# Second layernorm's normalisation of each tile moved from the scalar engine to the vector engine, with Pool's root chain shortened to match

A Trainium2 kernel in raw Bass, reviewed for correctness before it was run.

## The reference

~~~python
import numpy as np
import jax
import jax.numpy as jnp
def _softmax(x, axis=-1):
    return jax.nn.softmax(x, axis=axis)
def _gelu(x):
    return jax.nn.gelu(x, approximate=True)
def _silu(x):
    return jax.nn.silu(x)
def _sigmoid(x):
    return jax.nn.sigmoid(x)
def _layernorm(x, axis=-1, eps=1e-05):
    m = jnp.mean(x, axis=axis, keepdims=True)
    v = jnp.var(x, axis=axis, keepdims=True)
    return (x - m) / jnp.sqrt(v + eps)
def _scatter_add(tgt, idx, src, axis=0):
    return tgt.at[idx].add(src)
def _segment_sum(src, seg, n):
    return jax.ops.segment_sum(src, seg, n)
kernel_name = 'mk_flamingo_gated_d1_seqx_r4_039264'
def setup_inputs(seed: int=0):
    np.random.seed(seed)
    _w = jnp.asarray
    def _rec_inputs():
        import jax
        import jax.numpy as jnp
        _rk = jax.random.key(seed)
        x = -0.000125 + 0.9999 * jax.random.normal(jax.random.fold_in(_rk, 1), (4, 512, 512), jnp.float32)
        _lenS = 512 - jax.random.randint(jax.random.fold_in(_rk, 7), (4,), 0, max(1, 512 // 4) + 1, jnp.int32)
        _lenS2 = 512 - jax.random.randint(jax.random.fold_in(_rk, 8), (4,), 0, max(1, 512 // 4) + 1, jnp.int32)
        itok_BxS_13_99985 = jax.random.randint(jax.random.fold_in(_rk, 11), (4, 512), 13, 99986, jnp.int32)
        _ctx_2048P = jax.random.normal(jax.random.fold_in(_rk, 12), (4, 16, 512), jnp.float32)
        _ctx_2048c = jax.random.dirichlet(jax.random.fold_in(_rk, 512), 0.3 * jnp.ones((16,), jnp.float32), (4, 512))
        _ctx_2048t = jnp.einsum('bsk,bkd->bsd', _ctx_2048c, _ctx_2048P)
        _ctx_2048t = _ctx_2048t * jax.lax.rsqrt(jnp.mean(jnp.square(_ctx_2048t)) + 1e-12) * 0.953939
        ctx_2048 = 6.82029e-06 + 0.0200006 * (_ctx_2048t + 0.3 * jax.random.normal(jax.random.fold_in(_rk, 612), (4, 512, 512), jnp.float32))
        _g = jax.random.normal(jax.random.fold_in(_rk, 9001), (2, 1), jnp.float32)
        _g = jnp.sign(_g) * jnp.maximum(jnp.abs(_g), 1.0) + (_g == 0) * 1.0
        g_xattn = _g[0]
        g_ffn = _g[1]
        return (x, itok_BxS_13_99985, ctx_2048, g_xattn, g_ffn)
    x, itok_BxS_13_99985, ctx_2048, g_xattn, g_ffn = _rec_inputs()
    def _L0_xattn_setup():
        import jax, jax.numpy as jnp
        import numpy as np
        B, S, D = (4, 1024, 512)
        E = 4
        F = 2048 // E
        VOCAB = 25000
        key = jax.random.key(seed)
        k1, k2, k3, k4, k5 = jax.random.split(key, 5)
        hidden_states = jax.random.normal(k1, (B, S, D), dtype=jnp.float32)
        token_ids = jax.random.randint(k2, (B, S), 0, VOCAB, dtype=jnp.int64)
        Wg = jax.random.normal(k3, (E, F, D), dtype=jnp.float32) * 0.02
        Wu = jax.random.normal(k4, (E, F, D), dtype=jnp.float32) * 0.02
        Wd = jax.random.normal(k5, (E, D, F), dtype=jnp.float32) * 0.02
        return {'hidden_states': hidden_states, 'token_ids': token_ids, 'Wg': Wg, 'Wu': Wu, 'Wd': Wd}
    _L0_xattn_all = _L0_xattn_setup()
    _L0_xattn_in = {k: v for k, v in _L0_xattn_all.items() if k in ()}
    del _L0_xattn_all
    def _L0_ffn_setup():
        import jax, jax.numpy as jnp
        import numpy as np
        B, S, D, E, R, TOP_K = (4, 1024, 512, 6, 16, 2)
        key = jax.random.key(seed)
        ks = jax.random.split(key, 9)
        scale = 0.02
        return {'x': jax.random.normal(ks[0], (B, S, D), dtype=jnp.float32), 'W_base': jax.random.normal(ks[1], (D, D), dtype=jnp.float32) * scale, 'b_base': jax.random.normal(ks[2], (D,), dtype=jnp.float32) * scale, 'A_s': jax.random.normal(ks[3], (D, R), dtype=jnp.float32) * scale, 'B_s': jax.random.normal(ks[4], (R, D), dtype=jnp.float32) * scale, 'A_r': jax.random.normal(ks[5], (E, D, R), dtype=jnp.float32) * scale, 'B_r': jax.random.normal(ks[6], (E, R, D), dtype=jnp.float32) * scale, 'W_router': jax.random.normal(ks[7], (D, E), dtype=jnp.float32) * scale, 'b_router': jax.random.normal(ks[8], (E,), dtype=jnp.float32) * scale}
    _L0_ffn_all = _L0_ffn_setup()
    _L0_ffn_in = {k: v for k, v in _L0_ffn_all.items() if k in ('W_base', 'b_base', 'A_s', 'B_s', 'A_r', 'B_r', 'W_router', 'b_router')}
    del _L0_ffn_all
    return {'x': x, 'itok_BxS_13_99985': itok_BxS_13_99985, 'ctx_2048': ctx_2048, 'g_xattn': g_xattn, 'g_ffn': g_ffn, 'L0_ffn_W_base': _L0_ffn_in['W_base'], 'L0_ffn_b_base': _L0_ffn_in['b_base'], 'L0_ffn_A_s': _L0_ffn_in['A_s'], 'L0_ffn_B_s': _L0_ffn_in['B_s'], 'L0_ffn_A_r': _L0_ffn_in['A_r'], 'L0_ffn_B_r': _L0_ffn_in['B_r'], 'L0_ffn_W_router': _L0_ffn_in['W_router'], 'L0_ffn_b_router': _L0_ffn_in['b_router']}
def reference(x, itok_BxS_13_99985, ctx_2048, g_xattn, g_ffn, L0_ffn_W_base, L0_ffn_b_base, L0_ffn_A_s, L0_ffn_B_s, L0_ffn_A_r, L0_ffn_B_r, L0_ffn_W_router, L0_ffn_b_router):
    import jax
    import jax.numpy as jnp
    def _L0_xattn_ref(hidden_states, token_ids, Wg, Wu, Wd):
        import jax, jax.numpy as jnp
        import numpy as np
        B, S, D = (4, 1024, 512)
        E = 4
        F = 2048 // E
        VOCAB = 25000
        tokens_per_expert = VOCAB // E
        tid = jnp.clip(token_ids, 0, VOCAB - 1)
        expert_ids = jnp.minimum(tid // tokens_per_expert, E - 1)
        out = jnp.zeros_like(hidden_states)
        for e in range(E):
            g = jax.nn.silu(jnp.einsum('bsd,fd->bsf', hidden_states, Wg[e]))
            u = jnp.einsum('bsd,fd->bsf', hidden_states, Wu[e])
            y = jnp.einsum('bsf,df->bsd', g * u, Wd[e])
            out = jnp.where((expert_ids == e)[..., None], y, out)
        return out
    def _L0_ffn_ref(x, W_base, b_base, A_s, B_s, A_r, B_r, W_router, b_router):
        import jax, jax.numpy as jnp
        import numpy as np
        B, S, D, E, R, TOP_K = (4, 1024, 512, 6, 16, 2)
        base_out = jax.lax.stop_gradient(jnp.einsum('bsd,df->bsf', x, W_base) + b_base)
        shared_out = jnp.einsum('bsr,rf->bsf', jnp.einsum('bsd,dr->bsr', x, A_s), B_s)
        gates = jax.nn.softmax(jnp.einsum('bsd,de->bse', x, W_router) + b_router, axis=-1)
        topk_w, topk_i = jax.lax.top_k(gates, TOP_K)
        w_per_e = jnp.sum(topk_w[..., None] * jax.nn.one_hot(topk_i, E, dtype=x.dtype), axis=2)
        h = jnp.einsum('bsd,edr->bser', x, A_r)
        hw = h * w_per_e[..., None]
        routed_out = jnp.einsum('bser,erf->bsf', hw, B_r)
        return base_out + shared_out + routed_out
    x = x + jnp.tanh(g_xattn[0]) * _L0_xattn_ref(_layernorm(x, axis=-1), itok_BxS_13_99985, ctx_2048, ctx_2048, ctx_2048)
    x = x + jnp.tanh(g_ffn[0]) * _L0_ffn_ref(_layernorm(x, axis=-1), L0_ffn_W_base, L0_ffn_b_base, L0_ffn_A_s, L0_ffn_B_s, L0_ffn_A_r, L0_ffn_B_r, L0_ffn_W_router, L0_ffn_b_router)
    return x
_drawn_inputs = setup_inputs
def setup_inputs(seed=0):
    import zlib
    import numpy as np
    out = dict(_drawn_inputs(seed))
    spreads = {}
    factors = {'L0_ffn_b_base': 3.289,
     'L0_ffn_A_r': 5.225,
     'L0_ffn_B_r': 5.196,
     'L0_ffn_W_router': 6.275,
     'L0_ffn_b_router': 8.0}
    for name, (base, spread) in spreads.items():
        noise = np.random.default_rng([zlib.crc32(name.encode()), seed]).standard_normal(out[name].shape)
        drawn = base * np.exp(spread * noise) if base else spread * noise
        out[name] = jnp.asarray(drawn.astype(out[name].dtype))
    for name, factor in factors.items():
        out[name] = (out[name] * factor).astype(out[name].dtype)
    return out
~~~

## The kernel before

This version passed the check below.

Parts that the change does not touch are left out, as marked.

~~~python
from contextlib import ExitStack
import concourse.bass as bass
from concourse import mybir
ALU = mybir.AluOpType
ACT = mybir.ActivationFunctionType
AX = mybir.AxisListType
F32 = mybir.dt.float32
F32R = mybir.dt.float32r
F16 = mybir.dt.float16
BF16 = mybir.dt.bfloat16
I32 = mybir.dt.int32
P = 128
VOCAB = 25000
EPS = 1e-5
TOP_K = 2
WARM_UP = 29
WARM_BETWEEN = 5
EXTRA_AT = 8
def build_block(nc, x, ids, ct, gates, w_ffn, w_up, b_router, out):
    N, D = x.shape
    S = ct.shape[0]
    KC = D // P
    TILES = N // P
    EXTRAS = S - 1
    ITEMS = TILES + EXTRAS
    TPP = N // P
    PER_EXPERT = VOCAB // S
    E = b_router.shape[0]
    LORA = w_up.shape[0] - 1
    R = LORA // (E + 1)
    WN = w_ffn.shape[1]
    NA = (WN // 2 + 1) // 2 * 2
    NB = WN - NA
    BB = D - NA
    HR = BB + LORA
    assert NA <= 512 and NB <= 512 and LORA + 1 <= P and ITEMS == 19 and TILES == 16
    def tile_position(t):
        return t if t < EXTRA_AT else t + EXTRAS
    with ExitStack() as ctx:
        def sb(name, shape, dt=F32):
            return ctx.enter_context(nc.sbuf_tensor(name, shape, dt))
        def bank(name):
            return ctx.enter_context(nc.psum_tensor(name, [P, 512], F32))
        def sem(name):
            return ctx.enter_context(nc.semaphore(name))
        xg = sb("xg", [P, ITEMS * D])
        ct_split = sb("ct_split", [P, S * KC * 2 * D], F32R)
        ct_stage = sb("ct_stage", [P, S, KC, D])
        w_split = sb("w_split", [P, KC * 2 * WN], F16)
        up_split = sb("up_split", [LORA + 1, 2, D], F32R)
        w_stage = ct_stage[:, 0:2].rearrange("p s k n -> p (s k n)")[:, 0:KC * WN]
        up_stage = ct_stage[0:LORA + 1, 2, 0, :]
        h = sb("h", [P, D])
        scaled = [sb(f"scaled{turn}", [P, D]) for turn in range(3)]
        h2 = sb("h2", [P, D])
        centre = sb("centre", [P, 1])
        hT = sb("hT", [P, 2, D], F32R)
        silu = sb("silu", [P, D])
        act = sb("act", [P, D])
        actT = sb("actT", [P, 2, D], F32R)
        hT_1 = sb("hT_1", [P, 2, D], F32R)
        hTs = (hT, hT_1)
        h_split = [sb(f"h_split{slot}", [P, 2 * D], F16) for slot in range(2)]
        hT_half = [sb(f"hT_half{slot}", [P, 2 * KC, P], F16) for slot in range(2)]
        h2_split = [sb(f"h2_split{turn}", [P, 2 * D], F16) for turn in range(3)]
        h2T = [sb(f"h2T{turn}", [P, 2 * KC, P], F16) for turn in range(3)]
        hw = sb("hw", [P, LORA + 1])
        hwT = sb("hwT", [LORA + 1, 2, P], F32R)
        bn = sb("bn", [P, 6])
        stats = sb("stats", [P, 2])
        rstd = sb("rstd", [P, 1])
        var_eps = sb("var_eps", [P, 1])
        minus_half = sb("minus_half", [P, 1])
        gathered_mark = sb("gathered_mark", [P, 1])
        w_squares = sb("w_squares", [P, 1])
        w_total = sb("w_total", [P, 1])
        w_power = sb("w_power", [P, 4], I32)
# ... lines 78 to 97 left out
        slot_tile = sb("slot_tile", [P, TPP], I32)
        tile_starts = sb("tile_starts", [P, TILES - 1])
        begun = sb("begun", [P, EXTRAS, TILES - 1])
        item_tile = sb("item_tile", [P, ITEMS])
        in_item = sb("in_item", [P, TPP, ITEMS])
# ... lines 103 to 146 left out
        consts_ready = sem("consts_ready")
        pool_step = sem("pool_step")
        dve_step = sem("dve_step")
        gates_ready = sem("gates_ready")
# ... lines 151 to 163 left out
        y_done, x2_ready = sem("y_done"), sem("x2_ready")
        stats2_ready, rstd2_ready, h2_ready = sem("stats2_ready"), sem("rstd2_ready"), sem("h2_ready")
        h2_hi_ready, h2_lo_ready = sem("h2_hi_ready"), sem("h2_lo_ready")
        h2T_landed = [sem(f"h2T_landed{turn}") for turn in range(3)]
        w_squared, w_totalled, w_scale_ready = sem("w_squared"), sem("w_totalled"), sem("w_scale_ready")
# ... lines 169 to 178 left out
        LATE_KEY = S - 1
        DVE_ONEHOTS = TPP - 5
# ... lines 181 to 185 left out
        CONSTS = 13
        SUMMED = TILES - 2
# ... lines 188 to 190 left out
        H_POWER = 10
        DMA_FROM = 3
        W_LOAD_AT = 3
        W_SQUARE_AT = W_LOAD_AT + KC + 1
        W_SCALE_AT = W_SQUARE_AT + 1
        W_SPLIT_AT = W_SCALE_AT + 1
        W_TOP = 14
        S_TOTAL, S_INVERSE, S_W = 0, 1, 2
        def scale_of(which):
            return w_scale[:, which:which + 1].bitcast(F32)
        def cols(tensor, position, width=D):
            return tensor[:, bass.ds(position * width, width)]
        @block.sync
        def _(sp):
# ... lines 205 to 211 left out
            for q in range(DMA_FROM, ITEMS):
                sp.wait_ge(h_lo_ready, q - DMA_FROM + 1)
                sp.dma_start_transpose(hT_half[q % 2][:], h_split[q % 2][:]).then_inc(hT_landed[q % 2], 16)
            for l in range(TILES):
                sp.wait_ge(h2_lo_ready, l + 1)
                sp.dma_start_transpose(h2T[l % 3][:], h2_split[l % 3][:]).then_inc(h2T_landed[l % 3], 16)
            sp.wait_ge(x2_stored, 16 * SUMMED)
            for turn in range(3):
                sp.wait_ge(added[turn], 16 * len(range(turn, SUMMED, 3)))
            sp.wait_ge(out_stored, 16 * (TILES - SUMMED))
        @block.gpsimd
        def _(pool):
            nc.gpsimd.memset(before[:], 1.0).then_inc(pool_step, 1)
            nc.gpsimd.memset(scan_keep[:], 1.0).then_inc(pool_step, 1)
            nc.gpsimd.iota(iota_row[:], [[1, P]], base=0, channel_multiplier=0,
                           allow_small_or_imprecise_dtypes=True).then_inc(consts_ready, 1)
            nc.gpsimd.iota(partition_no[:], [[1, 1]], base=0, channel_multiplier=1,
                           allow_small_or_imprecise_dtypes=True).then_inc(consts_ready, 1)
            nc.gpsimd.iota(token_no[:], [[1, TPP]], base=0, channel_multiplier=TPP,
                           allow_small_or_imprecise_dtypes=True).then_inc(consts_ready, 1)
            nc.gpsimd.iota(tile_starts[:], [[P, TILES - 1]], base=P, channel_multiplier=0,
                           allow_small_or_imprecise_dtypes=True).then_inc(consts_ready, 1)
            nc.gpsimd.iota(item_tile[:, 0:EXTRA_AT], [[1, EXTRA_AT]], base=0, channel_multiplier=0,
                           allow_small_or_imprecise_dtypes=True).then_inc(consts_ready, 1)
            nc.gpsimd.iota(item_tile[:, EXTRA_AT + EXTRAS:], [[1, TILES - EXTRA_AT]], base=EXTRA_AT,
                           channel_multiplier=0,
                           allow_small_or_imprecise_dtypes=True).then_inc(consts_ready, 1)
            nc.gpsimd.iota(extra_key[:], [[1, EXTRAS]], base=1, channel_multiplier=0,
                           allow_small_or_imprecise_dtypes=True).then_inc(consts_ready, 1)
            nc.gpsimd.memset(ident[:], 0.0).then_inc(pool_step, 1)
            nc.gpsimd.memset(pair_least[:], 0.0).then_inc(pool_step, 1)
            pool.wait_ge(pool_step, 2)
            nc.gpsimd.affine_select(out=before[:], in_=before[:], compare_op=ALU.is_gt, fill=0.0,
                                    base=0, pattern=[[1, P]], channel_multiplier=-1
                                    ).then_inc(consts_ready, 1)
            keep = scan_keep[:].rearrange("p (s c) -> p s c", c=TPP)
            nc.gpsimd.affine_select(out=keep, in_=keep, compare_op=ALU.is_gt, fill=0.0, base=0,
                                    pattern=[[0, S], [1, TPP]], channel_multiplier=0
                                    ).then_inc(consts_ready, 1)
            pool.wait_ge(pool_step, 4)
            nc.gpsimd.affine_select(out=ident[:], in_=ident[:], compare_op=ALU.not_equal, fill=1.0,
                                    base=0, pattern=[[-1, P]], channel_multiplier=1
                                    ).then_inc(consts_ready, 1)
            nc.gpsimd.affine_select(out=pair_least[:], in_=pair_least[:], compare_op=ALU.is_ge,
                                    fill=-1.5e-38, base=0, pattern=[[-1, E], [1, E]],
                                    channel_multiplier=0).then_inc(consts_ready, 1)
            nc.gpsimd.memset(minus_half[:], -0.5).then_inc(consts_ready, 1)
            nc.gpsimd.memset(ones_f32[:], 1.0).then_inc(consts_ready, 1)
            pool.wait_ge(consts_ready, CONSTS)
            def root(n, done, step, divisor=1.0):
                nc.gpsimd.tensor_scalar(var_eps[:], stats[:, 1:2], EPS, divisor, ALU.add, ALU.mult
                                        ).then_inc(pool_step, 1)
                pool.wait_ge(pool_step, step)
                nc.gpsimd.tensor_tensor(rstd[:], var_eps[:], minus_half[:], ALU.pow).then_inc(done, 1)
                pool.wait_ge(done, n + 1)
            AHEAD = 4
            def gather(q):
                nc.gpsimd.indirect_dma_start(
                    cols(xg, q), None, x, bass.IndirectOffsetOnAxis(row_index[:, q:q + 1], 0)
                ).then_inc(x_landed[q], 16)
            def ct_lo(half):
                pool.wait_ge(ct_hi_ready, 2 * (S - 1) + half + 1)
                stage, hi, lo = ct_half(S - 1, half)
                if half:
                    pool.wait_ge(ct_lo_ready, S - 1)
                ins = nc.gpsimd.tensor_tensor(lo, stage, hi.bitcast(F32), ALU.subtract)
                if half:
                    ins.then_inc(ct_lo_ready, 1)
            pool.wait_ge(slot_lo_ready, 1)
            for c in range(DVE_ONEHOTS, TPP):
                nc.gpsimd.tensor_scalar(lo_onehot[:, c, :], iota_row[:], slot_lo[:, c:c + 1], None,
                                        ALU.is_equal).then_inc(pool_onehots_ready, 1)
            pool.wait_ge(rows_ready, 1)
            gather(0)
            gather(1)
            nc.gpsimd.memset(gathered_mark[:], 0.0).then_inc(first_gathered, 1)
            for q in range(2, AHEAD):
                gather(q)
            def store_x2(t):
                pool.wait_ge(x2_ready, target_done(t))
                q = tile_position(t)
                nc.gpsimd.indirect_dma_start(
                    out, bass.IndirectOffsetOnAxis(row_index[:, q:q + 1], 0), cols(xg, q), None
                ).then_inc(x2_stored, 16)
            next_gather, next_store = AHEAD, 0
            for n in range(ITEMS):
                pool.wait_ge(stats_ready, n + 1)
                root(n, rstd_ready, 4 + n + 1, 1.0 if n < DMA_FROM else 2.0 ** (-2 * H_POWER))
                if n == 1:
                    ct_lo(0)
                    ct_lo(1)
                else:
                    for q in range(next_gather, min(ITEMS, next_gather + (2 if n >= DMA_FROM else 1))):
                        gather(q)
                        next_gather = q + 1
                for t in range(next_store, min(SUMMED, next_store + 3)):
                    if target_done(t) <= n - 4:
                        store_x2(t)
                        next_store = t + 1
            def centred_root(n, step):
                nc.gpsimd.tensor_scalar(var_eps[:], stats[:, 1:2], EPS, 2.0 ** (-2 * H2_POWER), ALU.add, ALU.mult
                                        ).then_inc(pool_step, 1)
                pool.wait_ge(pool_step, step)
                if n:
                    pool.wait_ge(h2_ready, n)
                nc.gpsimd.tensor_tensor(rstd[:], var_eps[:], minus_half[:], ALU.pow).then_inc(pool_step, 1)
                pool.wait_ge(pool_step, step + 1)
                nc.gpsimd.tensor_scalar(centre[:], stats[:, 0:1], -1.0, rstd[:], ALU.mult, ALU.mult
                                        ).then_inc(rstd2_ready, 1)
                pool.wait_ge(rstd2_ready, n + 1)
            def tile_root(n):
                pool.wait_ge(stats2_ready, n + 1)
                centred_root(n, 4 + ITEMS + 2 * n + 1)
            def add_scaled(t):
                pool.wait_ge(scaled_ready, 2 * (t + 1))
                q = tile_position(t)
                nc.gpsimd.indirect_dma_start(
                    out, bass.IndirectOffsetOnAxis(row_index[:, q:q + 1], 0), scaled[t % 3][:], None,
                    compute_op=ALU.add).then_inc(added[t % 3], 16)
            tile_root(0)
            for n in (1, 2, 3):
                for t in range(next_store, min(SUMMED, next_store + 2)):
                    store_x2(t)
                    next_store = t + 1
                tile_root(n)
            for t in range(next_store, SUMMED):
                store_x2(t)
            for n in range(4, TILES + 3):
                if n < TILES:
                    tile_root(n)
                if n == 5:
                    pool.wait_ge(x2_stored, 16 * SUMMED)
                if 0 <= n - 5 < SUMMED:
                    add_scaled(n - 5)
            for t in range(SUMMED, TILES):
                pool.wait_ge(last_rows_ready, 2 * (t - SUMMED + 1))
                q = tile_position(t)
                nc.gpsimd.indirect_dma_start(
                    out, bass.IndirectOffsetOnAxis(row_index[:, q:q + 1], 0), cols(xg, q), None
                ).then_inc(out_stored, 16)
        @block.scalar
        def _(act_e):
            act_e.wait_ge(gates_loaded, 16)
            nc.scalar.activation(gates_t[:], gates_raw[:], ACT.Tanh).then_inc(gates_ready, 1)
            nc.scalar.preload_act_table(ACT.Silu)
            def ct_hi(s, half):
                act_e.wait_ge(ct_loaded[s], 16)
                stage, hi, lo = ct_half(s, half)
                nc.scalar.activation(hi, stage, ACT.Copy).then_inc(ct_hi_ready, 1)
            def w_hi(k):
                nc.scalar.activation(w_split[:, bass.ds(k * 2 * WN, WN)], cols(w_stage, k, WN), ACT.Copy,
                                     scale=scale_of(S_W)).then_inc(w_hi_ready, 1)
            def hT_hi(q, to=hT):
                act_e.wait_ge(hT_done, q + 1)
                nc.scalar.activation(to[:, 0], hT_ps[:], ACT.Copy).then_inc(hT_hi_ready, 1)
            def silu_of(q, bank=z_ps):
                act_e.wait_ge(z_done, q + 1)
                nc.scalar.activation(silu[:], bank[:], ACT.Silu).then_inc(silu_ready, 1)
            def actT_hi(q):
                act_e.wait_ge(actT_done, q + 1)
                nc.scalar.activation(actT[:, 0], actT_ps[:], ACT.Copy).then_inc(actT_hi_ready, 1)
            def landings_of(q):
                return len(range(q % 2 if q % 2 >= DMA_FROM else DMA_FROM + (q - DMA_FROM) % 2, q + 1, 2))
            def h_hi(q):
                act_e.wait_ge(h_ready, q + 1)
                if q >= DMA_FROM + 2:
                    act_e.wait_ge(hT_landed[q % 2], 16 * landings_of(q - 2))
                nc.scalar.activation(h_split[q % 2][:, 0:D], h[:], ACT.Copy).then_inc(h_hi_ready, 1)
            def widen(q):
                act_e.wait_ge(hT_landed[q % 2], 16 * landings_of(q))
                nc.scalar.activation(hTs[q % 2][:].rearrange("p a n -> p (a n)"),
                                     hT_half[q % 2][:].rearrange("p b t -> p (b t)"), ACT.Copy,
                                     scale=2.0 ** -H_POWER).then_inc(hT_ready, 1)
            def load_w(k):
                act_e.dma_start(cols(w_stage, k, WN), w_ffn[k * P:(k + 1) * P, :]).then_inc(w_loaded[k], 16)
            def h2_norm(l):
                act_e.wait_ge(rstd2_ready, l + 1)
                if l:
                    act_e.wait_ge(h2_lo_ready, l)
                nc.scalar.activation(h2[:], cols(xg, tile_position(l)), ACT.Identity, bias=centre[:], scale=rstd[:]
                                     ).then_inc(h2_ready, 1)
            def h2_hi(l):
                act_e.wait_ge(h2_ready, l + 1)
                nc.scalar.activation(h2_split[l % 3][:, 0:D], h2[:], ACT.Copy).then_inc(h2_hi_ready, 1)
            def expo(l):
                act_e.wait_ge(max_ready, l + 1)
                nc.scalar.activation(expd[:], logits[:], ACT.Exp, bias=neg_max[:],
                                     accum_out=exp_sum[:]).then_inc(exp_ready, 1)
            def hwT_hi(l):
                act_e.wait_ge(hwT_done, l + 1)
                nc.scalar.activation(hwT[:, 0], hwT_ps[0:LORA + 1, 0:P], ACT.Copy).then_inc(hwT_hi_ready, 1)
            def scale_a(t):
                act_e.wait_ge(up_done, t + 1)
                if t >= 3:
                    act_e.wait_ge(added[t % 3], 16 * (t // 3))
                nc.scalar.activation(scaled[t % 3][:, 0:NA], ffn_a[t % 3][:, 0:NA], ACT.Copy, scale=up_gate[:]
                                     ).then_inc(scaled_ready, 1)
            def scale_b(t):
                nc.scalar.activation(scaled[t % 3][:, NA:D], ffn_b[t % 3][:, 0:BB], ACT.Copy, scale=up_gate[:]
                                     ).then_inc(scaled_ready, 1)
            for s in range(LATE_KEY):
                ct_hi(s, 0)
                ct_hi(s, 1)
            hT_hi(0)
            ct_hi(LATE_KEY, 0)
            ct_hi(LATE_KEY, 1)
            hT_hi(1, to=hT_1)
            silu_of(0)
            actT_hi(0)
            silu_of(1, z_1_ps)
            hT_hi(2)
            actT_hi(1)
            h_hi(3)
            h_hi(4)
            silu_of(2)
            widen(3)
            actT_hi(2)
            for q in range(3, ITEMS):
                if q + 2 < ITEMS:
                    h_hi(q + 2)
                if q + 1 < ITEMS:
                    widen(q + 1)
                if q >= ITEMS - 2:
                    h2_norm(q - ITEMS + 2)
                silu_of(q)
                if q == ITEMS - 1:
                    nc.scalar.preload_act_table(ACT.Exp)
                if q >= ITEMS - 2:
                    h2_hi(q - ITEMS + 2)
                if q == W_SQUARE_AT:
                    for k in range(KC):
                        act_e.wait_ge(w_loaded[k], 16)
                    nc.scalar.activation(w_split[:].bitcast(BF16)[:, 0:KC * WN], w_stage, ACT.Square,
                                         accum_out=w_squares[:]).then_inc(w_squared, 1)
                if W_SPLIT_AT <= q < W_SPLIT_AT + KC:
                    if q == W_SPLIT_AT:
                        act_e.wait_ge(w_scale_ready, 1)
                    w_hi(q - W_SPLIT_AT)
                if q == W_SPLIT_AT + KC:
                    act_e.wait_ge(up_loaded, 16)
                    nc.scalar.activation(up_split[:, 0], up_stage, ACT.Copy).then_inc(w_hi_ready, 1)
                actT_hi(q)
                if W_LOAD_AT <= q < W_LOAD_AT + KC:
                    if q == W_LOAD_AT:
                        act_e.wait_ge(ct_lo_ready, 3)
                    load_w(q - W_LOAD_AT)
                if q == W_LOAD_AT + KC:
                    act_e.dma_start(up_stage, w_up).then_inc(up_loaded, 16)
            h2_norm(2)
            h2_hi(2)
            for l in range(1, TILES):
                expo(l - 1)
                if l + 2 < TILES:
                    h2_norm(l + 2)
                    h2_hi(l + 2)
                if l >= 2:
                    scale_a(l - 2)
                    scale_b(l - 2)
                hwT_hi(l - 1)
            expo(TILES - 1)
            hwT_hi(TILES - 1)
        @block.tensor
        def _(pe):
            pe.wait_ge(consts_ready, CONSTS)
            pe.wait_ge(totals_ready, 1)
            nc.tensor.matmul(sort_ps[:, 0:S], before[:], totals[:], start=True, stop=False)
            nc.tensor.matmul(sort_ps[:, 0:S], ones[:], totals_before[:], start=False, stop=True)
            nc.tensor.matmul(sort_ps[:, S:2 * S], ones[:], totals_before[:], start=True, stop=True
                             ).then_inc(bases_done, 1)
            for c in range(TPP):
                if c < DVE_ONEHOTS:
                    pe.wait_ge(perm_in_ready, c + 1)
                else:
                    pe.wait_ge(pool_onehots_ready, c - DVE_ONEHOTS + 1)
                last = nc.tensor.matmul(perm_ps[:, 0:ITEMS], lo_onehot[:, c, :], item_tokens[:, c],
# ... lines 487 to 550 left out
            BANK_A, BANK_B = 0, 1
# ... lines 552 to 658 left out
        def _(dve):
# ... lines 660 to 692 left out
            nc.vector.tensor_tensor_scan(
                totals_before[:, 1:S], scan_ones[:, 1:S], rank[:, 0:S - 1, TPP - 1], 0.0,
                ALU.mult, ALU.add).then_inc(totals_ready, 1)
            dve.wait_ge(bases_done, 1)
            after(tt(begun[:], sort_ps[:, S + 1:2 * S].unsqueeze(2).to_broadcast([P, EXTRAS, TILES - 1]),
# ... lines 698 to 704 left out
            after(ts(slot[:], slot1[:], -1.0, None, ALU.add),
                  reach(first_slot))
            ts(slot_lo[:], slot[:], P - 1, None, ALU.bitwise_and).then_inc(slot_lo_ready, 1)
            after(ts(slot_tile[:], slot[:], P.bit_length() - 1, None, ALU.logical_shift_right),
                  tt(target_table[:], item_tile[:], past_extras[:], ALU.add))
# ... lines 710 to 726 left out
            def gates_of_rows():
# ... lines 728 to 731 left out
                dve.wait_ge(gates_ready, 1)
                after(ts(gate_mask[:], gate_mask[:], gates_t[:, 0:1], None, ALU.mult))
            def item_stats(q):
                dve.wait_ge(x_landed[q], 16)
                if q >= DMA_FROM:
                    dve.wait_ge(stats_ready, q)
                nc.vector.bn_stats(bn[:], cols(xg, q)).then_inc(bn_ready, 1)
            def aggregate(done):
                nc.vector.bn_aggr(stats[:], bn[:]).then_inc(done, 1)
            def item_norm(q):
                dve.wait_ge(rstd_ready, q + 1)
                ts(h[:], cols(xg, q), stats[:, 0:1], rstd[:],
                   ALU.subtract, ALU.mult).then_inc(h_ready, 1)
            def hT_lo(q, to=hT):
                dve.wait_ge(hT_hi_ready, q + 1)
                tt(to[:, 1], hT_ps[:], to[:, 0].bitcast(F32), ALU.subtract).then_inc(hT_lo_ready, 1)
            def h_lo(q):
                dve.wait_ge(h_hi_ready, q - DMA_FROM + 1)
                tt(h_split[q % 2][:, D:], h[:], h_split[q % 2][:, 0:D], ALU.subtract).then_inc(h_lo_ready, 1)
            def item_aggregate(q):
                dve.wait_ge(bn_ready, q + 1)
                aggregate(stats_ready)
            def activate(q, bn_sem=None, bn_count=0, bank=z_ps):
                if bn_sem is not None:
                    dve.wait_ge(bn_sem, bn_count)
                dve.wait_ge(silu_ready, q + 1)
                tt(act[:], bank[:], silu[:], ALU.mult).then_inc(act_ready, 1)
            def actT_lo(q):
                dve.wait_ge(actT_hi_ready, q + 1)
                tt(actT[:, 1], actT_ps[:], actT[:, 0].bitcast(F32), ALU.subtract).then_inc(actT_lo_ready, 1)
            def add_product(q, target):
                dve.wait_ge(y_done, q + 1)
                rows = cols(xg, target)
                nc.vector.scalar_tensor_tensor(rows, y_ps[:], gate_mask[:, bass.ds(q, 1)], rows,
                                               ALU.mult, ALU.add).then_inc(x2_ready, 1)
            def target_of(q):
                return dve.value_load(target_table[0:1, bass.ds(q, 1)], min_val=0, max_val=ITEMS - 1)
# ... lines 769 to 772 left out
            def w_lo(k):
                dve.wait_ge(w_hi_ready, k + 1)
                nc.vector.scalar_tensor_tensor(
                    w_split[:, bass.ds((k * 2 + 1) * WN, WN)], cols(w_stage, k, WN), scale_of(S_W),
                    w_split[:, bass.ds(k * 2 * WN, WN)], ALU.mult, ALU.subtract).then_inc(w_lo_ready, 1)
            def w_scales():
                dve.wait_ge(w_totalled, 1)
                after(cp(w_total[:], squares_ps[:, 0:1]))
                after(ts(w_power[:, 0:1], w_total[:].bitcast(I32), 23, None, ALU.logical_shift_right))
                after(ts(w_power[:, 1:2], w_power[:, 0:1], 1.0, None, ALU.add))
                after(ts(w_power[:, 2:3], w_power[:, 1:2], 1, None, ALU.logical_shift_right))
                ts(w_power[:, S_INVERSE:S_INVERSE + 1], w_power[:, 2:3],
                   float(127 - W_TOP - H2_POWER - 63), None, ALU.add)
                ts(w_power[:, S_TOTAL:S_TOTAL + 1], w_power[:, 2:3], -1.0,
                   float(127 + W_TOP + H2_POWER + 63), ALU.mult, ALU.add)
                after(ts(w_power[:, 3:4], w_power[:, 2:3], -1.0, float(127 + W_TOP + 63), ALU.mult, ALU.add))
                after(cp(w_power[:, S_W:S_W + 1], w_power[:, 3:4]))
                after(ts(w_scale[:], w_power[:], 23, None, ALU.logical_shift_left))
                dve.wait_ge(gates_ready, 1)
                ts(up_gate[:], gates_t[:, 1:2], scale_of(S_INVERSE), None, ALU.mult).then_inc(w_scale_ready, 1)
                cp(hw[:, LORA:], scale_of(S_TOTAL))
            ct_lo(1, 0)
# ... lines 795 to 806 left out
            item_norm(2)
            actT_lo(0)
            def product_of(q):
                if EXTRA_AT <= q < EXTRA_AT + EXTRAS:
# ... lines 811 to 820 left out
            add_product(0, 0)
            actT_lo(1)
            item_stats(4)
            h_lo(3)
            item_aggregate(4)
            item_norm(4)
            item_stats(5)
            activate(2)
            h_lo(4)
            item_aggregate(5)
            add_product(1, 1)
            item_norm(5)
            actT_lo(2)
            def tile_stats(l):
                if l:
                    dve.wait_ge(stats2_ready, l)
                nc.vector.bn_stats(bn[:], cols(xg, tile_position(l))).then_inc(bn2_ready, 1)
            def tile_aggregate(l):
                dve.wait_ge(bn2_ready, l + 1)
                if l:
                    dve.wait_ge(rstd2_ready, l)
                aggregate(stats2_ready)
            def h2_lo(l):
                dve.wait_ge(h2_hi_ready, l + 1)
                tt(h2_split[l % 3][:, D:], h2[:], h2_split[l % 3][:, 0:D], ALU.subtract).then_inc(h2_lo_ready, 1)
            RSTEPS = 7
            def route(l, turn):
                ps = ffn_b[turn]
                n = [l * RSTEPS]
                def done(ins):
                    n[0] = n[0] + 1
                    ins.then_inc(router_step, 1)
                    dve.wait_ge(router_step, n[0])
                dve.wait_ge(ffn_done, l + 1)
                done(nc.vector.scalar_tensor_tensor(logits[:], ps[:, HR:HR + E], scale_of(S_INVERSE), br[:],
                                                    ALU.mult, ALU.add))
                nc.vector.tensor_reduce(neg_max[:], logits[:], axis=AX.X, op=ALU.max, negate=True
                                        ).then_inc(max_ready, 1)
                tt(pair_diff[:], logits[:].unsqueeze(1).to_broadcast([P, E, E]),
                   logits[:].unsqueeze(2).to_broadcast([P, E, E]), ALU.subtract).then_inc(router_step, 1)
                n[0] = n[0] + 1
                dve.wait_ge(router_step, n[0])
                done(tt(beats[:], pair_diff[:], pair_least[:], ALU.is_gt))
                done(nc.vector.tensor_reduce(beaten_by[:], beats[:], axis=AX.X, op=ALU.add))
                dve.wait_ge(exp_ready, l + 1)
                nc.vector.reciprocal(exp_inv[:], exp_sum[:]).then_inc(router_step, 1)
                n[0] = n[0] + 1
                done(nc.vector.scalar_tensor_tensor(chosen[:], beaten_by[:], float(TOP_K), expd[:],
                                                    ALU.is_lt, ALU.mult))
                done(ts(weights[:, 1:], chosen[:], exp_inv[:], None, ALU.mult))
                tt(hw[:, 0:LORA].rearrange("p (e r) -> p e r", r=R),
                   ps[:, BB:BB + LORA].rearrange("p (e r) -> p e r", r=R),
                   weights[:].unsqueeze(2).to_broadcast([P, E + 1, R]), ALU.mult).then_inc(hw_ready, 1)
            def hwT_lo(l):
                dve.wait_ge(hwT_hi_ready, l + 1)
                tt(hwT[:, 1], hwT_ps[0:LORA + 1, 0:P], hwT[:, 0].bitcast(F32), ALU.subtract
                   ).then_inc(hwT_lo_ready, 1)
            for q in range(3, ITEMS):
                if q == EXTRA_AT + 1:
                    for ahead in range(EXTRA_AT, ITEMS):
                        dve.wait_ge(x_landed[ahead], 16)
                if q + 2 < ITEMS:
                    h_lo(q + 2)
                if q + 3 < ITEMS:
                    item_stats(q + 3)
                else:
                    tile_stats(q + 3 - ITEMS)
                activate(q)
                if q + 3 < ITEMS:
                    item_aggregate(q + 3)
                else:
                    tile_aggregate(q + 3 - ITEMS)
                if q + 3 < ITEMS:
                    item_norm(q + 3)
                    dve.wait_ge(h_ready, q + 4)
                product_of(q - 1)
                if q >= ITEMS - 2:
                    h2_lo(q + 2 - ITEMS)
                actT_lo(q)
                if q == W_SCALE_AT:
                    w_scales()
                if W_SPLIT_AT <= q < W_SPLIT_AT + KC:
                    w_lo(q - W_SPLIT_AT)
                if q == W_SPLIT_AT + KC:
                    dve.wait_ge(w_hi_ready, KC + 1)
                    tt(up_split[:, 1], up_stage, up_split[:, 0].bitcast(F32), ALU.subtract).then_inc(w_lo_ready, 1)
            tile_stats(3)
            h2_lo(2)
            tile_aggregate(3)
            dve.wait_ge(br_loaded, 16)
            for l in range(1, TILES):
                route(l - 1, (l - 1) % 3)
                if l == 1:
                    add_product(ITEMS - 1, ITEMS - 1)
                if l + 3 < TILES:
                    tile_stats(l + 3)
                    tile_aggregate(l + 3)
                if l + 2 < TILES:
                    h2_lo(l + 2)
                hwT_lo(l - 1)
            def add_up(l, turn, each_bank=False):
                dve.wait_ge(up_done, l + 1)
                q = tile_position(l)
                for ps, lo_col, hi_col in ((ffn_a[turn], 0, NA), (ffn_b[turn], NA, D)):
                    if each_bank and lo_col > 0:
                        dve.wait_ge(up_done, l + 2)
                    rows = xg[:, q * D + lo_col:q * D + hi_col]
                    nc.vector.scalar_tensor_tensor(rows, ps[:, 0:hi_col - lo_col], up_gate[:], rows,
                                                   ALU.mult, ALU.add).then_inc(last_rows_ready, 1)
            route(TILES - 1, 0)
            add_up(TILES - 2, 2)
            hwT_lo(TILES - 1)
            add_up(TILES - 1, 0, each_bank=True)
def kernel(x, itok_BxS_13_99985, ctx_2048, g_xattn, g_ffn, L0_ffn_W_base, L0_ffn_b_base, L0_ffn_A_s,
           L0_ffn_B_s, L0_ffn_A_r, L0_ffn_B_r, L0_ffn_W_router, L0_ffn_b_router):
    import concourse.bacc as bacc
    import numpy as np
    from concourse.bass_utils import run_bass_kernel_spmd
    D = x.shape[-1]
# ... lines 940 to 954 left out
    args = [nc.dram_tensor(name, a.shape, mybir.dt.from_np(a.dtype), kind="ExternalInput").ap()
            for name, a in arrays.items()]
    out = nc.dram_tensor("out", arrays["x_rows"].shape, F32, kind="ExternalOutput").ap()
# ... lines 958 to 961 left out
~~~

## The change

The second layernorm no longer needs a `centre` bias computed on Pool. Pool produces only `rstd`, through the same `root` helper that the item phase uses, and the vector engine computes `(x - mean) * rstd` in one `tensor_scalar`. This removes one Pool instruction and two Pool waits per tile, and takes a full-width activation off the scalar engine. The new `h2_norm` calls are placed in the vector stream so that `h2_hi`, `h2_lo` and the transposes follow as before.

~~~diff
--- before.py
+++ after.py
@@ -52,9 +52,8 @@
         up_stage = ct_stage[0:LORA + 1, 2, 0, :]
         h = sb("h", [P, D])
         scaled = [sb(f"scaled{turn}", [P, D]) for turn in range(3)]
         h2 = sb("h2", [P, D])
-        centre = sb("centre", [P, 1])
         hT = sb("hT", [P, 2, D], F32R)
         silu = sb("silu", [P, D])
         act = sb("act", [P, D])
         actT = sb("actT", [P, 2, D], F32R)
@@ -307,22 +306,11 @@
                 for t in range(next_store, min(SUMMED, next_store + 3)):
                     if target_done(t) <= n - 4:
                         store_x2(t)
                         next_store = t + 1
-            def centred_root(n, step):
-                nc.gpsimd.tensor_scalar(var_eps[:], stats[:, 1:2], EPS, 2.0 ** (-2 * H2_POWER), ALU.add, ALU.mult
-                                        ).then_inc(pool_step, 1)
-                pool.wait_ge(pool_step, step)
-                if n:
-                    pool.wait_ge(h2_ready, n)
-                nc.gpsimd.tensor_tensor(rstd[:], var_eps[:], minus_half[:], ALU.pow).then_inc(pool_step, 1)
-                pool.wait_ge(pool_step, step + 1)
-                nc.gpsimd.tensor_scalar(centre[:], stats[:, 0:1], -1.0, rstd[:], ALU.mult, ALU.mult
-                                        ).then_inc(rstd2_ready, 1)
-                pool.wait_ge(rstd2_ready, n + 1)
             def tile_root(n):
                 pool.wait_ge(stats2_ready, n + 1)
-                centred_root(n, 4 + ITEMS + 2 * n + 1)
+                root(n, rstd2_ready, 4 + ITEMS + n + 1, 2.0 ** (-2 * H2_POWER))
             def add_scaled(t):
                 pool.wait_ge(scaled_ready, 2 * (t + 1))
                 q = tile_position(t)
                 nc.gpsimd.indirect_dma_start(
@@ -383,14 +371,8 @@
                                      hT_half[q % 2][:].rearrange("p b t -> p (b t)"), ACT.Copy,
                                      scale=2.0 ** -H_POWER).then_inc(hT_ready, 1)
             def load_w(k):
                 act_e.dma_start(cols(w_stage, k, WN), w_ffn[k * P:(k + 1) * P, :]).then_inc(w_loaded[k], 16)
-            def h2_norm(l):
-                act_e.wait_ge(rstd2_ready, l + 1)
-                if l:
-                    act_e.wait_ge(h2_lo_ready, l)
-                nc.scalar.activation(h2[:], cols(xg, tile_position(l)), ACT.Identity, bias=centre[:], scale=rstd[:]
-                                     ).then_inc(h2_ready, 1)
             def h2_hi(l):
                 act_e.wait_ge(h2_ready, l + 1)
                 nc.scalar.activation(h2_split[l % 3][:, 0:D], h2[:], ACT.Copy).then_inc(h2_hi_ready, 1)
             def expo(l):
@@ -430,10 +412,8 @@
                 if q + 2 < ITEMS:
                     h_hi(q + 2)
                 if q + 1 < ITEMS:
                     widen(q + 1)
-                if q >= ITEMS - 2:
-                    h2_norm(q - ITEMS + 2)
                 silu_of(q)
                 if q == ITEMS - 1:
                     nc.scalar.preload_act_table(ACT.Exp)
                 if q >= ITEMS - 2:
@@ -456,14 +436,12 @@
                         act_e.wait_ge(ct_lo_ready, 3)
                     load_w(q - W_LOAD_AT)
                 if q == W_LOAD_AT + KC:
                     act_e.dma_start(up_stage, w_up).then_inc(up_loaded, 16)
-            h2_norm(2)
             h2_hi(2)
             for l in range(1, TILES):
                 expo(l - 1)
                 if l + 2 < TILES:
-                    h2_norm(l + 2)
                     h2_hi(l + 2)
                 if l >= 2:
                     scale_a(l - 2)
                     scale_b(l - 2)
@@ -839,8 +817,12 @@
                 dve.wait_ge(bn2_ready, l + 1)
                 if l:
                     dve.wait_ge(rstd2_ready, l)
                 aggregate(stats2_ready)
+            def h2_norm(l):
+                dve.wait_ge(rstd2_ready, l + 1)
+                ts(h2[:], cols(xg, tile_position(l)), stats[:, 0:1], rstd[:],
+                   ALU.subtract, ALU.mult).then_inc(h2_ready, 1)
             def h2_lo(l):
                 dve.wait_ge(h2_hi_ready, l + 1)
                 tt(h2_split[l % 3][:, D:], h2[:], h2_split[l % 3][:, 0:D], ALU.subtract).then_inc(h2_lo_ready, 1)
             RSTEPS = 7
@@ -884,8 +866,10 @@
                 if q + 3 < ITEMS:
                     item_stats(q + 3)
                 else:
                     tile_stats(q + 3 - ITEMS)
+                if q >= ITEMS - 2:
+                    h2_norm(q + 2 - ITEMS)
                 activate(q)
                 if q + 3 < ITEMS:
                     item_aggregate(q + 3)
                 else:
@@ -893,26 +877,29 @@
                 if q + 3 < ITEMS:
                     item_norm(q + 3)
                     dve.wait_ge(h_ready, q + 4)
                 product_of(q - 1)
+                actT_lo(q)
                 if q >= ITEMS - 2:
                     h2_lo(q + 2 - ITEMS)
-                actT_lo(q)
                 if q == W_SCALE_AT:
                     w_scales()
                 if W_SPLIT_AT <= q < W_SPLIT_AT + KC:
                     w_lo(q - W_SPLIT_AT)
                 if q == W_SPLIT_AT + KC:
                     dve.wait_ge(w_hi_ready, KC + 1)
                     tt(up_split[:, 1], up_stage, up_split[:, 0].bitcast(F32), ALU.subtract).then_inc(w_lo_ready, 1)
+            h2_norm(2)
             tile_stats(3)
             h2_lo(2)
             tile_aggregate(3)
             dve.wait_ge(br_loaded, 16)
             for l in range(1, TILES):
                 route(l - 1, (l - 1) % 3)
                 if l == 1:
                     add_product(ITEMS - 1, ITEMS - 1)
+                if l + 2 < TILES:
+                    h2_norm(l + 2)
                 if l + 3 < TILES:
                     tile_stats(l + 3)
                     tile_aggregate(l + 3)
                 if l + 2 < TILES:
~~~

## The check

The check is the build for the chip, then a run in the instruction-level simulator with its race detector on. The run must end, and the outputs must be finite and agree with the reference within bounds. The ways it can end:

A. it passes
B. a data race: two accesses to the same memory (SBUF, PSUM or DRAM) that nothing orders, a PSUM bank conflict among them
C. a semaphore race: a wait that different increments can meet, or an increment or clear that is not ordered with a wait and can change what the wait sees
D. deadlock or hang: instructions wait on each other for ever, whether the build finds the cycle, the simulator stops, or the run times out
E. NaN or inf turns up in an output or on the way
F. wrong values: finite, but they differ from the reference by more than the check allows
G. a read of memory that was never written or still holds another tile's data, or an access out of bounds
H. the build refuses the kernel: no space, an operand or instruction that the hardware rules do not allow, or a check of the builder such as low-precision accumulation
I. the chip stops the program with an error

## The review, before the run

**Counts.** `pool_step` reaches 4 in the setup and 4+19 = 23 after the items. `root(n, rstd2_ready, 4 + ITEMS + n + 1, ...)` adds one per tile, so the steps 24 to 39 match. `rstd2_ready` and `h2_ready` each rise by one per tile. `h2_norm` runs for 0 and 1 (q = 17, 18), for 2 after the loop, and for 3 to 15 (l = 1 to 13). That is 16 calls, matching the 16 `h2_hi`.

**Deadlock.** `h2_norm(0)` needs `tile_root(0)`, which needs `tile_aggregate(0)` at q = 16. `h2_norm(1)` needs `tile_root(1)`. The old `tile_aggregate(2)` already waited for that count before the same `product_of(17)`, so the Pool stores ahead of it see the same `x2_ready`. In the l loop, `h2_norm(l+2)` uses the `tile_aggregate(l+2)` of the previous trip. ACT's `h2_hi` then waits on a DVE instruction that does not depend on it. No cycle found.

**`rstd`.** Pool's `pow` for tile n overwrites what `h2_norm(n-1)` reads. Every `h2_norm(n-1)` precedes `tile_aggregate(n)` on DVE, and Pool waits `stats2_ready, n + 1`. This is ordered if a later DVE completion covers earlier ones. The kernel already relies on that for the unsignalled `cp(hw[:, LORA:], ...)`.

**`h2_split`, `h2T`.** `h2_hi(l+2)` still follows `expo(l-1)`, which implies `ffn(l-1)` and therefore the landed transpose. Safe.

**`h2` against ACT.** `h2_lo(l-1)` waits `h2_hi_ready, l` before `h2_norm(l)` comes up, so ACT's read is finished. Safe.

**`xg`.** The runtime-addressed extra products are over by q = 11. Later products write other fixed columns. Safe.

**Numerics.** The same formula without the folded bias. The scale `2.0 ** (-2 * H2_POWER)` is kept.

**DVE against itself: least trust.** The existing code puts a wait between a DVE read and a later DVE overwrite of the same bytes, or has an indirect chain. `tile_stats` waits `stats2_ready, l` only because the previous `bn_aggr` read `bn`. The loop waits `h_ready, q + 4` after `item_norm`, before a runtime-addressed write into `xg`. Pool's `root` ends with `pool.wait_ge(done, n + 1)` before `var_eps` is rewritten. Program order alone was apparently not taken as ordering.

The new placements at q = 17, q = 18 and the tail, with real numbers:

- q = 17: `tile_stats(1)`, `h2_norm(0)` (reads `stats[:, 0:1]`), `activate(17)`, `tile_aggregate(1)` (writes `stats`). The aggregate waits `bn2_ready` 2, signalled by `tile_stats(1)` ahead of the norm, and `rstd2_ready` 1. `activate(17)` waits `silu_ready` 18, which ACT signals before `h2_hi(0)`. None of these proves that `h2_norm(0)` has finished. `h2_norm(1)` and `tile_aggregate(2)` repeat this at q = 18.
- q = 17 to 18: `h2_lo(0)` reads `h2`, then `tile_stats(2)`, then `h2_norm(1)` writes `h2`. The waits are `stats2_ready` 2 and `rstd2_ready` 2, both derived from `tile_aggregate(1)`, which precedes `h2_lo(0)`.
- Tail: `h2_lo(1)` is followed directly by `h2_norm(2)`, whose only wait is `rstd2_ready` 3, derived from `tile_aggregate(2)`, again earlier than `h2_lo(1)`.

In the l loop both hazards close. `tile_aggregate(l+3)` waits a `bn2_ready` signalled after `h2_norm(l+2)`, and the waits inside `route` cover the previous `h2_lo`. In the item phase `h_lo` precedes `item_aggregate`, so `rstd_ready` covers it.

The old ACT version had `act_e.wait_ge(h2_lo_ready, l)`. The new function has no counterpart, and `tile_aggregate` does not wait on `h2_ready`. An in-order vector pipe would probably still give correct values, so wrong numbers are unlikely. The question is whether the race detector accepts same-engine write-after-read by program order. The waits in the older code suggest it does not.

A 0.34, B 0.58, C 0.01, D 0.03, E 0.005, F 0.02, G 0.005, H 0.005, I 0.005

Forecast: B

## The result

The version failed with a data race.

~~~text
RaceCondition: Single-core race (core 0)
WRITE(stats) without proper synchronization with prior op READ(stats) which is DVE instruction #201, but this WRITE is only synchronized with DVE instructions through #200.
Prior Instruction I-3439 : DVE TensorScalarPtr wait:S[rstd2_ready]>=1 out=[dt.float32@h2_set:[[512, 128], [1, 512]]] in=[dt.float32@xg_set:[[9728, 128], [1, 512]], dt.float32@stats_set:[[2, 128], [1, 1]], dt.float32@rstd_set:[[1, 128], [1, 1]]] op0=AluOpType.subtract reverse0=False op1=AluOpType.mult reverse1=False apply_transpose=False is_tensor_scalar_addr=False is_scalar_tensor_tensor=False is_tensor_tensor_scan=False negate_second_output=False  update:S[h2_ready]++1
Current Instruction I-3444 : DVE BNStatsAggregate wait:S[rstd2_ready]>=1 out=[dt.float32@stats_set:[[2, 128], [1, 2]]] in=[dt.float32@bn_set:[[6, 128], [1, 6]]]  update:S[stats2_ready]++1
~~~

## The repair

A later version passed the same check. Against the failing version:

~~~diff
--- before.py
+++ after.py
@@ -810,22 +810,24 @@
             item_norm(5)
             actT_lo(2)
             def tile_stats(l):
                 if l:
                     dve.wait_ge(stats2_ready, l)
                 nc.vector.bn_stats(bn[:], cols(xg, tile_position(l))).then_inc(bn2_ready, 1)
             def tile_aggregate(l):
                 dve.wait_ge(bn2_ready, l + 1)
                 if l:
-                    dve.wait_ge(rstd2_ready, l)
+                    dve.wait_ge(h2_ready, l)
                 aggregate(stats2_ready)
             def h2_norm(l):
                 dve.wait_ge(rstd2_ready, l + 1)
+                if l:
+                    dve.wait_ge(h2_lo_ready, l)
                 ts(h2[:], cols(xg, tile_position(l)), stats[:, 0:1], rstd[:],
                    ALU.subtract, ALU.mult).then_inc(h2_ready, 1)
             def h2_lo(l):
                 dve.wait_ge(h2_hi_ready, l + 1)
                 tt(h2_split[l % 3][:, D:], h2[:], h2_split[l % 3][:, 0:D], ALU.subtract).then_inc(h2_lo_ready, 1)
             RSTEPS = 7
             def route(l, turn):
                 ps = ffn_b[turn]
                 n = [l * RSTEPS]
~~~

## Which parts matter

Each of these was run through the same check:

- only the part of the repair at lines 819 to 819 (from `dve.wait_ge(rstd2_ready, l)`) of the failing version: failed with a data race ("RaceCondition: Single-core race (core 0) / WRITE(h2) without proper synchronization with prior op READ(h2) which is DVE instruction #206, but this WRITE is only synchronized with DVE instructions through #203. / Prior Instruction I-3450 : DVE TensorTensor wait:S[h2_hi_ready]>=1 out=[dt.float16@h2_split0_set+512:[[1024, 128], [1, 512]]] in=[dt.float32@h2_set:[[512, 128], [1, 512]], dt.float16@h2_split0_set:[[1024, 128], [1, 512]]] op=AluOpType.subtract  update:S[h2_lo_ready]++1")
- only the part of the repair at lines 823 to 823 (from `ts(h2[:], cols(xg, tile_position(l)), stats[:, 0:1], rstd[:],`) of the failing version: failed with a data race, as before

## Why

**The fault.** `stats` has a new reader that no wait in front of `tile_aggregate(1)` covers. Before the change, Pool read the mean for `centre`, and that instruction carried `.then_inc(rstd2_ready, 1)`. So `rstd2_ready` at l meant that every read of `stats` for tile l-1 was over. The line `dve.wait_ge(rstd2_ready, l)` in `tile_aggregate` was therefore enough.

After the change, the vector engine reads `stats[:, 0:1]` in `h2_norm`, and that read comes after `dve.wait_ge(rstd2_ready, l + 1)`. The semaphore now rises before the last read of `stats`, but `tile_aggregate` still relied on it.

**The message.** At q = 17 the DVE order is `tile_stats(1)`, `h2_norm(0)`, `activate(17)`, `tile_aggregate(1)`. The prior instruction writes `h2` and reads `stats` after `S[rstd2_ready]>=1`, which is `h2_norm(0)`, DVE #201. The current one is `BNStatsAggregate` with `S[rstd2_ready]>=1`, which is `tile_aggregate(1)`.

Its waits show these things:
- `bn2_ready` at 2 proves `tile_stats(1)`, the instruction directly before `h2_norm(0)`, so #200.
- `rstd2_ready` at 1 proves Pool's root for tile 0, which follows the older `tile_aggregate(0)`.
- `activate(17)` waits for `silu_of(17)`, which ACT runs before `h2_hi(0)`, so it adds no proof of `h2_norm(0)`.

That gives "only synchronized with DVE instructions through #200". The same gap recurs at q = 18 between `h2_norm(1)` and `tile_aggregate(2)`. No run above reports that pair by itself.

**A second gap, in `h2`.** The deleted ACT function had `act_e.wait_ge(h2_lo_ready, l)`, and the DVE version dropped it. Counting on from #201 with one instruction per call gives `activate(17)` 202, `tile_aggregate(1)` 203, `product_of(16)` 204, `actT_lo(17)` 205, `h2_lo(0)` 206. The body of `product_of` is left out above, but the count fits the tool's numbers. The latest DVE instruction that any wait proves finished before the later `h2_norm(1)` is `tile_aggregate(1)`, that is #203. The run with only the first part of the repair reports exactly this: a read of `h2` at #206, covered through #203.

**The repair.** Both parts are needed, and the runs show it:
- `dve.wait_ge(h2_ready, l)` in `tile_aggregate` waits for the completion of `h2_norm(l-1)`, the new last reader of `stats`. Nothing is lost by dropping `rstd2_ready`, because `h2_norm(l-1)` itself waited for `rstd2_ready` at l. Alone, it leaves the `h2` race.
- `if l: dve.wait_ge(h2_lo_ready, l)` in `h2_norm` restores the wait on the last DVE read of `h2`. Alone, it failed with a data race, as before: `h2_norm(0)` gets no wait from it, so nothing new stands in front of `tile_aggregate(1)`.

Each wait names the completion of the reader whose bytes are about to be overwritten. They therefore create a real order and do not merely quiet the checker. Both awaited increments belong to instructions that come earlier in the DVE stream, so they add no cycle. All changed lines of the repair belong to one of these two parts.

**Not settled.** Nothing above shows the output values of the failing version, since the detector stopped it. In the l loop, later waits appear to close both hazards already. A repair that guards only the first few tiles is not run.

## On a chip

Nothing shown settles it. The Trainium skill's page "VectorE: DVE Perf Modes" measures stale data for same-engine read-after-write without a semaphore, but it gives no measurement for a write after an earlier read on the same engine, which is the case here. Harm on silicon is therefore neither demonstrated nor ruled out, and only the checker's objection is certain.

## The review in hindsight

The review was right, in letter and in cause. The deciding step was to list each wait in front of `tile_aggregate(1)` and ask which DVE instruction it proves: "None of these proves that `h2_norm(0)` has finished." The tool reported that same pair of instructions.

It also named the second hazard, `h2_lo(0)` against `h2_norm(1)`, with the proofs stopping at `tile_aggregate(1)`. The partial repair then showed it as #206 against coverage through #203. It noticed that the deleted `act_e.wait_ge(h2_lo_ready, l)` "has no counterpart" and that `tile_aggregate` "does not wait on `h2_ready`", which are the two waits the repair adds.

The open point was whether the detector accepts program order on one engine. The review inferred that it does not from the older code's DVE-to-DVE waits, such as `dve.wait_ge(stats2_ready, l)` in `tile_stats`. The inference held. No real flaw stands out.

## What to carry to other kernels

When a read moves to another engine, or to after the signal that used to follow it, re-derive what that semaphore proves, and make every later overwriter wait for the new last reader. When an instruction moves between engines, account for each wait of the old version, because reader and writer sharing an engine did not make a wait redundant for this race detector. Tracing how far each wait covers the engine's own stream can find such a gap before a run. A second race may stand behind the first, as the partial repair showed here.
